# A change to a kernel

A Trainium2 kernel in raw Bass. Each change is traced through the code before it is run; then its result is given, and at the end why.

## The inputs

From the reference program:

~~~python
kernel_name = 'mk_gnn_preln_d2_gnn_r64_6399ad'
_drawn_inputs = setup_inputs
def setup_inputs(seed: int=0):
    np.random.seed(seed)
    _w = jnp.asarray
    def _rec_inputs():
        import jax
        import jax.numpy as jnp
        _gk = jax.random.key(seed)
        x = -0.0008691 + 1 * jax.random.normal(jax.random.fold_in(_gk, 1), (100000, 128), jnp.float32)
        _s = jax.random.randint(jax.random.fold_in(_gk, 2), (12500,), 0, 100000, jnp.int32)
        _d = jax.random.randint(jax.random.fold_in(_gk, 3), (12500,), 0, 100000, jnp.int32)
        _loop = jnp.arange(100000, dtype=jnp.int32)
        src = jnp.concatenate([_s, _d, _loop])
        dst = jnp.concatenate([_d, _s, _loop])
        _o = jnp.argsort(dst, stable=True)
        src = src[_o]
        dst = dst[_o]
        return (x, src, dst)
    x, src, dst = _rec_inputs()
    def _L0_gnn_setup():
        import jax, jax.numpy as jnp
        import numpy as np
        N = 10000
        E = 10000
        D_IN = 128
        D_OUT = 128
        key = jax.random.key(seed)
        k1, k2, k3, k4, k5, k6 = jax.random.split(key, 6)
        x = jax.random.normal(k1, (N, D_IN), dtype=jnp.float32)
        edge_index = jax.random.randint(k2, (2, E), 0, N, dtype=jnp.int64)
        s = 1.0 / np.sqrt(D_IN)
        W_self = jax.random.uniform(k3, (D_OUT, D_IN), jnp.float32, -s, s)
        b_self = jax.random.uniform(k4, (D_OUT,), jnp.float32, -s, s)
        W_neigh = jax.random.uniform(k5, (D_OUT, D_IN), jnp.float32, -s, s)
        b_neigh = jax.random.uniform(k6, (D_OUT,), jnp.float32, -s, s)
        return {'x': x, 'edge_index': edge_index, 'W_self': W_self, 'b_self': b_self, 'W_neigh': W_neigh, 'b_neigh': b_neigh}
    _L0_gnn_all = _L0_gnn_setup()
    _L0_gnn_in = {k: v for k, v in _L0_gnn_all.items() if k in ('W_self', 'b_self', 'W_neigh', 'b_neigh')}
    del _L0_gnn_all
    def _L1_gnn_setup():
        import jax, jax.numpy as jnp
        import numpy as np
        N_NODES = 100000
        N_EDGES = 9375
        D_FEAT = 128
        key = jax.random.key(seed)
        k1, k2 = jax.random.split(key)
        x = jax.random.normal(k1, (N_NODES, D_FEAT), dtype=jnp.float32)
        edge_index = jax.random.randint(k2, (2, N_EDGES), 0, N_NODES, dtype=jnp.int64)
        return {'x': x, 'edge_index': edge_index}
    _L1_gnn_all = _L1_gnn_setup()
    _L1_gnn_in = {k: v for k, v in _L1_gnn_all.items() if k in ()}
    del _L1_gnn_all
    return {'x': x, 'src': src, 'dst': dst, 'L0_gnn_W_self': _L0_gnn_in['W_self'], 'L0_gnn_b_self': _L0_gnn_in['b_self'], 'L0_gnn_W_neigh': _L0_gnn_in['W_neigh'], 'L0_gnn_b_neigh': _L0_gnn_in['b_neigh']}
def setup_inputs(seed=0):
    import zlib
    import numpy as np
    out = dict(_drawn_inputs(seed))
    spreads = {}
    factors = {}
    for name, (base, spread) in spreads.items():
        noise = np.random.default_rng([zlib.crc32(name.encode()), seed]).standard_normal(out[name].shape)
        drawn = base * np.exp(spread * noise) if base else spread * noise
        out[name] = jnp.asarray(drawn.astype(out[name].dtype))
    for name, factor in factors.items():
        out[name] = (out[name] * factor).astype(out[name].dtype)
    return out
~~~

## The kernel

This version passes the check below. Parts that the changes do not touch are left out, as marked.

~~~python
from contextlib import ExitStack
import concourse.bass as bass
from concourse import mybir
f32 = mybir.dt.float32
bf16 = mybir.dt.bfloat16
i32 = mybir.dt.int32
ALU = mybir.AluOpType
ACT = mybir.ActivationFunctionType
AX = mybir.AxisListType
P = 128
D = 128
BT = 8
GT = 4
PAIRS = BT // 2
ROWS = BT + PAIRS
DRAWS = 3
ROWS1 = BT + DRAWS
HALF = 32
XW = 132
SLOTS = 64
RING = (10, 9)
EARLY = 6
# ... lines 23 to 36 stand in the diff
WIN = 208
LOOKED = 200
def padded_sizes(n, e):
    nodes = -(-n // (BT * P)) * (BT * P)
    edges = -(-e // P) * P
    assert edges - e <= nodes - n
    return nodes, edges, edges - e
def window_sizes(edges):
    per = -(-edges // (SAMPLE * P))
    return per, -(-(SAMPLE * P * per + WIN) // WIN) * WIN
def gnn(nc, x, src, dst, w_self, b_self, w_neigh, b_neigh, samples, pairs, out, loops):
    N, E = x.shape[0], src.shape[0]
    assert N < 1 << SHIFT and N % (BT * P) == 0 and dst.shape[0] == E + 1
    NB = N // (BT * P)
    NT = NB * BT
    ITERS = [(NB - GATHER_AHEAD - 1) // r for r in RING]
    ER = P
    EC = E // ER
    assert ER * EC == E
    TP = 112
    TB = NT // TP
    assert TP * TB == NT
    PER, REACH = window_sizes(E)
    LAST_SAMPLE = float(P * PER - 1)
    GROUP_BLOCKS = TP // BT
    COLS = GROUP_BLOCKS * PAIRS
    CHECKS = 8
# ... lines 64 to 70 stand in the diff
    COUNT_AT, SUM_AT = 87, 90
    NO_LINK = float(1 << 26)
    TOP = float(P << SHIFT)
    NG = N // P
    def first(i, n):
        return isinstance(i, int) and i < n
    def place(l, turn, off):
        return turn * RING[l] + off, off % RING[l], turn + off // RING[l] + 1
    def landed(l, s, turn, off):
        before = 16 * PAIRS * len(range(s, NB, RING[0])) if l else 0
        return before + 16 * (PAIRS, DRAWS)[l] * place(l, turn, off)[2]
    def there(l, turn, off):
# ... lines 83 to 88 stand in the diff
                step(0, off)
            return
        for off in range(-GATHER_AHEAD, RING[l]):
            step(0, off)
        with eng.Fori(1, ITERS[l]) as turn:
            for off in range(RING[l]):
                step(turn, off)
        for off in range(ITERS[l] * RING[l], NB + LAG[0]):
            step(0, off)
# ... lines 98 to 104 stand in the diff
                q = slice(SLOTS * a, SLOTS * a + SLOTS)
                yield (table[q, :, n0:n1].rearrange("p j n -> p n j"),
                       banks[k][q, 0:BT * (n1 - n0)].rearrange("p (n a j) -> p n a j", a=2, j=PAIRS)[:, :, a, :])
    def either(eng, fast, general):
        eng.wait_ge(s_flag, 1)
        with eng.If(eng.value_load(flag[0:1, 0:1], min_val=0, max_val=1)):
            fast()
        with eng.Else():
# ... lines 113 to 117 left out
    with ctx:
# ... lines 119 to 122 left out
        def sem(name):
            return ctx.enter_context(nc.semaphore(name))
# ... lines 125 to 132 left out
        brow = sb("brow", [1, 2, D])
        bsum = sb("bsum", [1, 2, D])
        bpart = sb("bpart", [1, 3, GT, D], bf16)
        bias3 = sb("bias3", [P, GT * D], bf16)
        ones3 = sb("ones3", [P, P], bf16)
        parts1 = sb("parts1", [P, BT], bf16)
        es = sb("es", [ER, EC], i32)
        ed = sb("ed", [ER, EC], i32)
# ... lines 141 to 157 left out
        fillrow = sb("fillrow", [P, PAIRS, NB])
# ... lines 159 to 165 left out
        work = sb("work", [P, TB * EC])
        SRC = sb("SRC", [P, PAIRS, NB + max(LOT)], i32)
        DL = sb("DL", [P, PAIRS, NB])
        DISL = sb("DISL", [P, PAIRS, NB])
        held = sb("held", [P, 3, PAIRS, NB])
        moved = sb("moved", [P, 3, PAIRS, NB])
        joint = sb("joint", [P, 2, NB])
        DL1 = sb("DL1", [P, PAIRS, NB])
        SRC1 = sb("SRC1", [P, DRAWS, NB + max(LOT)], i32)
# ... lines 175 to 177 left out
        assert 3 * EC + 3 * NT <= (max(RING) - EARLY) * SLOT
        en = late[0:ER, 0:EC].bitcast(i32)
        part = late[0:ER, EC:3 * EC].bitcast(i32).rearrange("p (k c) -> p k c", k=2)
        starts, passed, hot = (late[:, 3 * EC + NT * k:3 * EC + NT * (k + 1)] for k in range(3))
# ... lines 182 to 193 left out
        sizes = (HR[0] * BT * XW, HT * 2 * GT * P, 2 * 2 * GT * P)
        area = sb("area", [P, max(sum(sizes), 9 * (EC + P) // 2)])
# ... lines 196 to 199 left out
        PADDED = -(-EC // P) * P
        of_edges = area[:, 0:9 * PADDED // 2].bitcast(bf16).rearrange("p (k c) -> p k c", k=9)
        digits = of_edges[:, 0:6, :].rearrange("p (e k) c -> p e k c", e=2)
        facts = of_edges[:, 6:9, :]
# ... lines 204 to 223 left out
        def gen(w, dt=f32):
            v = work[:, g_at[0]:g_at[0] + w]
            g_at[0] += w
            assert g_at[0] <= TB * EC
# ... lines 228 to 236 left out
        p_T = [ps(f"p_T{g}", [P, GT * P]) for g in range(2)]
        p_O = [ps(f"p_O{k}", [P, GT * P]) for k in range(BANKS)]
# ... lines 239 to 258 left out
        s_edges = sem("edges_loaded")
        s_part = sem("digit_cut")
        s_w = sem("weights_loaded")
# ... lines 262 to 266 left out
        s_win = [sem(f"window_gathered{g}") for g in range(TB)]
        s_wT = sem("weights_transposed")
        s_wcopied = sem("weights_copied")
        s_facts = sem("edge_facts_ready")
        s_digits = sem("digits_ready")
        s_prod = sem("check_products_ready")
        s_prod_read = sem("check_products_read")
        s_codes = sem("codes_doubled")
        s_codeT = sem("codes_turned")
# ... lines 276 to 281 stand in the diff
        s_half = sem("half_of_products_done")
        s_moved = sem("links_moved")
        s_tab1 = sem("second_tables_ready")
        s_sums = sem("row_sums_ready")
        s_total = sem("totals_ready")
        s_total_read = sem("totals_read")
        s_flag = sem("flag_ready")
        s_blank = sem("bias_rows_blank")
# ... lines 290 to 330 left out
        def _(sp):
            sp.dma_start(S8[:, :], samples).then_inc(s_samples, 16)
            sp.dma_start(wraw[:, 0, :], w_self).then_inc(s_w, 16)
            sp.dma_start(wraw[:, 1, :], w_neigh).then_inc(s_w, 16)
            sp.dma_start(brow[0:1, 0, :], b_self.rearrange("(a n) -> a n", a=1)).then_inc(s_w, 16)
            sp.dma_start(brow[0:1, 1, :], b_neigh.rearrange("(a n) -> a n", a=1)).then_inc(s_w, 16)
            sp.dma_start(es[:, :], src.rearrange("(r c) -> r c", c=EC)).then_inc(s_edges, 16)
            sp.dma_start(ed[:, :], dst[0:E].rearrange("(r c) -> r c", c=EC)).then_inc(s_edges, 16)
            sp.dma_start(en[:, :], dst[1:E + 1].rearrange("(r c) -> r c", c=EC)).then_inc(s_edges, 16)
            def load(l, turn, off):
                i, s, _ = place(l, turn, off)
                source, w = ((x, D), (x1_table, XW))[l]
                sp.dma_start(X[:, s, 0:BT * w],
                             source[bass.ds(i * (BT * P), BT * P), :].rearrange("(p j) d -> p (j d)", p=P)
                             ).then_inc(x_loaded[s], 16)
            def store(l, turn, off):
                i, s, _ = place(l, turn, off)
                target, w = ((x1_table, XW), (out, D))[l]
                sp.dma_start(target[bass.ds(i * (BT * P), BT * P), :].rearrange("(p j) d -> p (j d)", p=P),
                             Y[l][:, off % HR[l], 0:BT * w]).then_inc(stored[l][off % HR[l]], 16)
            def step(l, turn, off):
                old = off - LAG[l]
                if not there(l, turn, old):
                    return
                sp.wait_ge(y_ready[l], place(l, turn, old)[0] + 1)
# ... lines 356 to 361 stand in the diff
            sp.wait_ge(s_blank, 1)
            for k in range(3):
# ... lines 364 to 370 stand in the diff
            def move_links(k):
                if k == MOVE_AT:
                    sp.wait_ge(s_held, 1)
                for n, (to, of, j) in enumerate(moves()):
                    if MOVE_AT + n // 4 == k:
                        for t in range(2):
                            sp.dma_start(moved[to, t, slot_of(of), :], held[of, t, j, :]).then_inc(s_moved, 16)
            def step0(turn, off):
                step(0, turn, off)
                move_links(off)
            schedule(0, sp, step0)
            for s in range(HR[0]):
                sp.wait_ge(stored[0][s], 16 * len(range(s, NB, HR[0])))
            def fast():
                for s in range(RING[1]):
                    load(1, 0, s)
                schedule(1, sp, lambda turn, off: step(1, turn, off))
                for s in range(HR[1]):
                    sp.wait_ge(stored[1][s], 16 * len(range(s, NB, HR[1])))
            def general():
                sp.wait_ge(g_clean, 1)
                for k, table in enumerate((sum_out, sum_in)):
                    with sp.Fori(0, NB) as i:
                        sp.dma_start(table[bass.ds(i * (BT * P), BT * P), :].rearrange("(p j) d -> p (j d)", p=P),
                                     g_zero).then_inc(g_zeroed, 16)
                    sp.wait_ge(g_zeroed, 16 * NB * (k + 1))
                for r, source, sums, target, w in ((2, x, sum_out, x1_table, XW), (4, x1_table, sum_in, out, D)):
                    sp.wait_ge(gs["put"][r - 1], 16 * EC)
                    def tile(n, r0):
                        v = D if r == 2 else XW
                        if not first(n, 1):
                            sp.wait_ge(gs["put"][r], 16 * n)
                        sp.dma_start(g_rows[:, 0:v], source[bass.ds(r0, P), 0:v]).then_inc(gs["got"][r], 16)
                        sp.dma_start(g_own, sums[bass.ds(r0, P), :]).then_inc(gs["got"][r], 16)
                        sp.dma_start(g_in, sum_in[bass.ds(r0, P), :]).then_inc(gs["got"][r], 16)
                        sp.wait_ge(gs["new"][r], n + 1)
                        sp.dma_start(target[bass.ds(r0, P), :], g_y[:, 0:w]).then_inc(gs["put"][r], 16)
                    tile(0, 0)
                    with sp.Fori(1, NG) as n:
                        tile(n, n * P)
                    sp.wait_ge(gs["put"][r], 16 * NG)
            either(sp, fast, general)
        @block.gpsimd
        def _(pool):
# ... lines 415 to 421 left out
            pool.wait_ge(s_const, 4)
            nc.gpsimd.affine_select(out=ident[:, :], in_=ident[:, :], compare_op=ALU.not_equal, fill=1.0,
                                    base=0, pattern=[[-1, P]], channel_multiplier=1).then_inc(s_const, 1)
            nc.gpsimd.iota(iota_n[:, :], pattern=[[1, P]], base=0, channel_multiplier=0,
                           allow_small_or_imprecise_dtypes=True).then_inc(s_const, 1)
            nc.gpsimd.iota(fillrow[:, :, :], pattern=[[2, PAIRS], [BT * P, NB]], base=0, channel_multiplier=BT,
                           allow_small_or_imprecise_dtypes=True).then_inc(s_const, 1)
            def window(b):
# ... lines 430 to 435 stand in the diff
            pool.wait_ge(s_ptr, len(LOOKUPS))
            for b in range(len(LOOKUPS[0]), TB):
                window(b)
            nc.gpsimd.iota(iota_2[:, 0:DRAWS, :], pattern=[[0, DRAWS], [1, P]], base=0, channel_multiplier=0,
                           allow_small_or_imprecise_dtypes=True).then_inc(s_const, 1)
            nc.gpsimd.iota(iota_2[:, DRAWS:PAIRS, :], pattern=[[0, 1], [1, P]], base=P, channel_multiplier=0,
                           allow_small_or_imprecise_dtypes=True).then_inc(s_const, 1)
            pool.wait_ge(s_pad, 1)
            def stage(l, turn, off):
                i, s, _ = place(l, turn, off)
                n = min(LOT[l], NB - i) if isinstance(i, int) else LOT[l]
                if not first(i, RING[l]):
                    pool.wait_ge(st_ready[l], i - RING[l] + LOT[l])
# ... lines 449 to 452 left out
                nc.gpsimd.tensor_copy(IDX[:, s:s + n, 0:(PAIRS, DRAWS)[l]],
                                      (SRC, SRC1)[l][:, :, bass.ds(i, n)].rearrange("p k b -> p b k")
                                      ).then_inc(idx_staged[l], 1)
            def may_gather(l, turn, off):
# ... lines 457 to 463 left out
                pool.wait_ge(idx_staged[l], turn * (RING[l] // LOT[l]) + off // LOT[l] + 1)
                pool.sem_inc(idx_seen[l], 1)
            def last_row(turn, off):
# ... lines 467 to 474 left out
                nc.gpsimd.tensor_scalar(h, row(0, s, r), scale[:, s, r:r + 1], shift[:, s, r:r + 1],
                                        ALU.mult, ALU.add).then_inc(row_scaled, 1)
# ... lines 477 to 479 left out
            def factors(turn, off):
                i, s, uses = place(1, turn, off)
                uses = uses + len(range(s, NB, RING[0]))
# ... lines 483 to 490 left out
                nc.gpsimd.tensor_tensor(factor[:, s, BT:ROWS1], got(s)[:, 0:DRAWS, D], moved[:, 2, 0:DRAWS, bass.ds(i, 1)
                                                                                           ].rearrange("p k b -> p (k b)"),
                                        ALU.mult).then_inc(factored, 1)
            def step(l, turn, off):
                if l == 0 and there(l, turn, off + 1):
                    last_row(turn, off + 1)
                if l == 1 and there(l, turn, off + 2):
                    if first(place(1, turn, off + 2)[0], 1):
# ... lines 499 to 505 stand in the diff
                    stage(l, turn, off + 1)
                if not there(l, turn, off):
                    return
                may_gather(l, turn, off)
                table, w = ((x, D), (x1_table, XW))[l]
                for k in range((PAIRS, DRAWS)[l]):
                    nc.gpsimd.indirect_dma_start(
                        got(s)[:, k, 0:w], None, table,
                        bass.IndirectOffsetOnAxis(ap=IDX[:, s, k:k + 1], axis=0)).then_inc(gathered[s], 16)
            stage(0, 0, 0)
            schedule(0, pool, lambda turn, off: step(0, turn, off))
            def fast():
                for s in range(HR[0]):
                    pool.wait_ge(stored[0][s], 16 * len(range(s, NB, HR[0])))
# ... lines 520 to 522 left out
            def general():
                pool.wait_ge(g_zeroed, 16 * 2 * NB)
                for r, table, sums in ((0, x, sum_out), (1, None, sum_in), (3, x1_table, sum_in)):
# ... lines 526 to 547 left out
                    with pool.Fori(1, EC) as c:
                        lot(c)
                    pool.wait_ge(gs["put"][r], 16 * EC)
            either(pool, fast, general)
        @block.scalar
        def _(act):
            def digit(n):
                act.wait_ge(s_part, n + 1)
                nc.scalar.activation(digits[:, n // 3, n % 3, 0:EC], part[:, n % 2, :], ACT.Copy, bias=1.0
                                     ).then_inc(s_digits, 1)
            def take_codes(g):
                act.wait_ge(s_codeT, g + 1)
                if g > 0:
                    act.wait_ge(s_tab, g)
                for a in range(2):
                    q = slice(SLOTS * a, SLOTS * a + SLOTS)
                    last = nc.scalar.activation(codeT[q, :, :].rearrange("p j n -> p n j"),
                                                turned(g)[q, :].rearrange("p (n a j) -> p n a j", a=2, j=PAIRS)[:, :, a, :],
                                                ACT.Copy, bias=TOP, scale=-1.0)
                last.then_inc(s_coded, 1)
# ... lines 568 to 577 stand in the diff
                act.wait_ge(st_ready[l], i + 1)
                n = (ROWS, ROWS1)[l]
                nc.scalar.activation(sd[:, s, 0:n], ST[:, s, 0:n, 2], ACT.Sqrt, bias=eps[:, 0:1], scale=1.0 / D
                                     ).then_inc(sd_ready[l], 1)
            def normalise(l, turn, off, rows):
                i, s, _ = place(l, turn, off)
                y = off % HR[l]
                if rows[0] == 0:
# ... lines 586 to 598 left out
            def spill_h(turn, off, g):
# ... lines 600 to 602 left out
                    act.wait_ge(prod_ready[g], i - HT + 1)
                nc.scalar.copy(hT[:, off % HT, g, :], p_T[g][:, :]).then_inc(hT_sb, 1)
            def spill_a(turn, off, g):
                i, _, _ = place(0, turn, off)
                act.wait_ge(aT_ps, i + 1)
                nc.scalar.copy(aT[:, off % 2, g, :], p_T[g][:, :]).then_inc(aT_sb, 1)
            def root_degrees(turn, off):
                i, _, _ = place(0, turn, off)
# ... lines 611 to 617 stand in the diff
                if there(0, turn, off):
                    spill_h(turn, off, 0)
                    spill_h(turn, off, 1)
                if there(0, turn, off - 1):
                    root_degrees(turn, off - 1)
                if starting:
                    for i in due(off, ROOT_AHEAD):
                        root(0, turn, i)
# ... lines 626 to 644 left out
            for o, i in table_parts(DISL, banks_dis):
                last = nc.scalar.copy(o, i)
# ... lines 647 to 652 left out
            def general():
                for r, n in ((0, EC), (2, NG), (3, EC)):
# ... lines 655 to 665 left out
        def _(pe):
# ... lines 667 to 671 left out
                                    ).then_inc(s_codeT, 1)
            pe.wait_ge(s_const, 5)
            pe.wait_ge(s_w, 64)
            nc.tensor.transpose(p_O[2][:, 0:D], wraw[:, 0, :], ident[:, :]).then_inc(s_wT, 1)
            nc.tensor.transpose(p_O[2][:, D:2 * D], wraw[:, 1, :], ident[:, :]).then_inc(s_wT, 1)
            pe.wait_ge(s_hot, 1)
            for b in range(TB):
                last = nc.tensor.matmul(found(b), hot[:, TP * b:TP * b + TP], S8f[:, :], start=True, stop=True)
# ... lines 680 to 686 stand in the diff
            for m, (left, right) in enumerate(pairs_of):
                for c in range(0, PADDED, P):
                    other = ones3[:, :] if right is None else right[:, c:c + P]
                    last = nc.tensor.matmul(product(m), left[:, c:c + P], other, start=(c == 0), stop=(c == PADDED - P))
            last.then_inc(s_prod, 1)
            pe.wait_ge(s_wcopied, 1)
            pe.wait_ge(s_bias, 48)
            def transpose_h(turn, off, g):
# ... lines 695 to 697 left out
                for j in range(GT):
                    last = nc.tensor.matmul(p_T[g][:, P * j:P * j + P], H[0][:, off % HR[0], GT * g + j, :], ident[:, :],
                                            start=(j == 0), stop=False, is_transpose=True, skip_group_check=True)
                last.then_inc(hT_ps, 1)
            def aggregate(turn, off):
# ... lines 703 to 717 left out
                for j in range(GT):
                    for g in range(2):
                        q = slice(SLOTS * g, SLOTS * g + SLOTS)
                        nc.tensor.matmul(p_T[g][:, P * j:P * j + P], H[0][q, p, BT + j, :], SEL[0][q, p, j, :],
                                         start=False, stop=(j == GT - 1), skip_group_check=True)
# ... lines 723 to 733 left out
            def neighbours(turn, off, g):
# ... lines 735 to 741 left out
                for j in range(GT):
# ... lines 743 to 746 left out
            def selves(turn, off, g):
# ... lines 748 to 751 left out
                for j in range(GT):
                    c = slice(P * j, P * j + P)
                    last = nc.tensor.matmul(out0(off, g)[:, c], hT[:, off % HT, g, c], wsT[:, :],
                                            start=False, stop=(j == GT - 1), skip_group_check=True)
                last.then_inc(prod_ready[g], 1)
            def step0(turn, off):
# ... lines 758 to 770 left out
                if off == NB:
                    pe.wait_ge(s_dis2, 1)
                    pe.wait_ge(prod_used[1], NB - 2)
                    pe.wait_ge(sdeg_ready, NB)
# ... lines 775 to 781 left out
            def step1(turn, off):
# ... lines 783 to 788 left out
                for half in range(2):
# ... lines 790 to 792 left out
                    for draw, part_of, col in ((0, 0, half), (1, 1, 2 + half), (2, 2, half), (2, 3, 2 + half)):
                        for g in range(2):
                            q = slice(HALF * (2 * half + g), HALF * (2 * half + g) + HALF)
                            last = nc.tensor.matmul(outs1[p][g][:, P * col:P * col + P], SEL[1][q, p, part_of, :],
                                                    H[1][q, p, BT + draw, :], start=False,
# ... lines 798 to 802 left out
            def general():
                for g in range(2):
                    pe.wait_ge(prod_used[g], NB)
                pe.wait_ge(s_disl, 1)
                nc.tensor.matmul(p_n[0][:, 0:2 * D], ones[0:1, :], brow[0:1, :, :].rearrange("p a b -> p (a b)"),
                                 start=True, stop=True).then_inc(g_ord, 1)
                for r in (0, 1, 3):
# ... lines 810 to 820 left out
                    with pe.Fori(1, EC) as c:
# ... lines 822 to 837 left out
        def _(dve):
# ... lines 839 to 847 left out
            def done(ins):
                wait_steps(counted(ins))
            V.memset(ones3[:, :], 1.0)
            V.memset(of_edges[:, :, EC:PADDED], 0.0).then_inc(s_facts, 1)
            dve.wait_ge(s_samples, 16)
            V.tensor_copy(S8f[:, 0:PER], S8[:, 0:PER])
            done(V.tensor_copy(next8[:, :], S8[:, PER:PER + 1]))
            dve.wait_ge(s_const, 3)
            done(V.tensor_scalar(passed, starts, S8f[:, 0:1], None, ALU.is_gt))
            V.scalar_tensor_tensor(hot, starts, next8[:, 0:1], passed, ALU.is_le, ALU.mult).then_inc(s_hot, 1)
# ... lines 858 to 863 stand in the diff
                for b in LOOKUPS[n]:
                    last = V.tensor_scalar(seen[:, :], found(b)[:, 0:PER], start[:, b:b + 1], None, ALU.is_lt, ALU.add,
                                           accum_out=cnt_in[:, b:b + 1])
                    if b != LOOKUPS[n][-1]:
                        done(last)
                done(last)
                for b in LOOKUPS[n]:
                    last = V.scalar_tensor_tensor(ptr_f[:, b:b + 1], cnt_in[:, b:b + 1], -1.0, found(b)[:, PER:PER + 1],
                                                  ALU.add, ALU.add)
                done(last)
                done(V.tensor_scalar(ptr_f[:, c], ptr_f[:, c], 0.0, LAST_SAMPLE, ALU.max, ALU.min))
                V.tensor_scalar(ptr_i[:, c], ptr_f[:, c], float(2 * SAMPLE), None, ALU.mult).then_inc(s_ptr, 1)
            def cut_digit(n):
                e, k = divmod(n, len(CUTS))
                if n >= 2:
# ... lines 879 to 888 stand in the diff
                V.tensor_tensor(mark[:, 0, :], w[:, 0:LOOKED, 0], w[:, 0:LOOKED, 1], ALU.is_equal)
                done(V.tensor_tensor(mark[:, 1, :], w[:, 0:LOOKED, 0], w[:, 1:LOOKED + 1, 0], ALU.not_equal))
                done(V.tensor_tensor(mark[:, 2, :], mark[:, 0, :], mark[:, 1, :], ALU.mult))
                done(V.scalar_tensor_tensor(mark[:, 0, :], w[:, 0:LOOKED, 0], start[:, b:b + 1], mark[:, 2, :],
                                            ALU.is_lt, ALU.max))
            def code_links(b):
                w = win[:, b, :].rearrange("p (n k) -> p n k", k=2)
                V.tensor_scalar(wd[:, :], w[:, 0:LOOKED, 0], end[:, b:b + 1], -float(1 << SHIFT), ALU.subtract, ALU.mult)
                done(V.scalar_tensor_tensor(mark[:, 1, :], mark[:, 0, :], -NO_LINK, w[:, 0:LOOKED, 1], ALU.mult, ALU.subtract))
                done(V.tensor_tensor(wd[:, :], wd[:, :], mark[:, 1, :], ALU.add))
            def draw(b, r):
                done(V.max(codes[:, b, 8 * r:8 * r + 8], wd[:, :]))
                if 8 * r + 8 < SLOTS:
                    done(V.match_replace(wd[:, :], codes[:, b, 8 * r:8 * r + 8], wd[:, :], -1.0))
# ... lines 903 to 909 left out
            def decode(g):
# ... lines 911 to 917 left out
                done(V.tensor_tensor(picked[:, 0, :, :], decoded[:, 1, :, :], decoded[:, 2, :, :], ALU.add))
                V.scalar_tensor_tensor(picked[:, 1, :, :], DL[:, :, c], float(P), fillrow[:, :, c], ALU.is_ge, ALU.mult)
                done(V.tensor_tensor(picked[:, 2, :, :], decoded[:, 3, :, :], picked[:, 0, :, :], ALU.add))
                V.scalar_tensor_tensor(SRC[:, :, c], picked[:, 2, :, :], float(N - 1), picked[:, 1, :, :], ALU.min, ALU.add
                                       ).then_inc(s_tab, 1)
            def hold_links():
                dve.wait_ge(s_tab, TB)
                done(V.tensor_scalar(held[:, 2, :, :], DL[:, :, :], float(P), None, ALU.is_lt))
                V.scalar_tensor_tensor(held[:, 0, :, :], DL[:, :, :], 1.0, held[:, 2, :, :], ALU.add, ALU.mult)
                V.tensor_tensor(held[:, 1, :, :], SRC[:, :, 0:NB], held[:, 2, :, :], ALU.mult).then_inc(s_held, 1)
            def join_links(part_of):
                if part_of == 0:
                    dve.wait_ge(s_moved, 16 * 2 * 4 * PAIRS)
                    V.tensor_scalar(DL1[:, 0:2, :], moved[:, 0, 0:2, :], -1.0, None, ALU.add)
                    V.tensor_scalar(joint[:, 0, :], moved[:, 0, 3, :], 0.0, float(P), ALU.is_gt, ALU.mult)
                    done(V.tensor_tensor(joint[:, 1, :], moved[:, 0, 2, :], moved[:, 0, 3, :], ALU.add))
                    for k in (2, 3):
                        last = V.scalar_tensor_tensor(DL1[:, k, :], joint[:, 1, :], -1.0, joint[:, 0, :], ALU.add, ALU.add)
                    done(last)
                if part_of == 1:
                    V.scalar_tensor_tensor(held[:, 2, 0:DRAWS, :], DL1[:, 0:DRAWS, :], 0.0, fillrow[:, 0:DRAWS, :],
                                           ALU.is_lt, ALU.mult)
                    done(V.tensor_tensor(moved[:, 1, 2, :], moved[:, 1, 2, :], moved[:, 1, 3, :], ALU.add))
                    done(V.tensor_scalar(moved[:, 1, 0:DRAWS, :], moved[:, 1, 0:DRAWS, :], float(N - 1), None, ALU.min))
                    V.tensor_tensor(SRC1[:, :, 0:NB], moved[:, 1, 0:DRAWS, :], held[:, 2, 0:DRAWS, :], ALU.add
                                    ).then_inc(s_tab1, 1)
# ... lines 944 to 959 stand in the diff
                    last = V.tensor_tensor(diag[:, 4 * h:4 * h + 4, :], p_O[3 + h][:, :].rearrange("p (a b) -> p a b", a=4),
                                           ident[:, :].rearrange("p (a n) -> p a n", a=1).to_broadcast([P, 4, P]), ALU.mult)
                last.then_inc(s_prod_read, 1)
            def add_products():
                dve.wait_ge(s_prod_read, 1)
                done(V.tensor_reduce(sums[:, :], diag[:, :, :], AX.X, ALU.add))
                V.tensor_copy(rowsum[:, 0:2], sums[:, 0:2])
                done(V.tensor_tensor(rowsum[:, 3:6], sums[:, 2:5], sums[:, 5:8], ALU.subtract))
            def count_full():
                done(V.tensor_scalar(cnt_in[:, :], codes[:, :, SLOTS - 1], 1.0, None, ALU.is_ge))
                done(V.tensor_reduce(rowsum[0:TP, 2:3], cnt_in[:, :], AX.X, ALU.add))
# ... lines 971 to 977 left out
            def read_totals():
# ... lines 979 to 982 left out
                done(V.scalar_tensor_tensor(verdict[0:1, 0, :], verdict[0:1, 0, :], 1024.0, verdict[0:1, 1, :],
                                            ALU.mult, ALU.add))
            def judge():
                done(V.tensor_tensor(verdict[0:1, 0, :], verdict[0:1, 0, :], verdict[0:1, 2, :], ALU.not_equal))
                done(V.tensor_reduce(bad[0:1, :], verdict[0:1, 0, :], AX.X, ALU.add))
                V.tensor_scalar(flag[0:1, :], bad[0:1, :], 0.0, None, ALU.is_equal).then_inc(s_flag, 1)
            flat = [t[:, :, :].rearrange("p b n -> p (b n)") for t in (roots, again, upto)]
            def links_of(part_of):
                if part_of == 0:
                    done(V.tensor_scalar(upto[:, :, :], codes[:, :, :], 0.0, -1.0, ALU.max, ALU.mult))
                    done(V.tensor_scalar(dli[:, :, :], upto[:, :, :], TOP, None, ALU.add))
                if part_of == 1:
                    done(V.tensor_scalar(dli[:, :, :], dli[:, :, :], SHIFT, None, ALU.arith_shift_right))
                    V.memset(again[:, :, 0:1], 0.0)
                    done(V.tensor_tensor(again[:, :, 1:SLOTS], dli[:, :, 1:SLOTS], dli[:, :, 0:SLOTS - 1], ALU.is_equal))
                if part_of == 2:
                    done(V.tensor_tensor_scan(flat[0], flat[1], ones_row[:, :], 0.0, ALU.mult, ALU.add))
# ... lines 1000 to 1007 left out
                if part_of == 6:
                    for a, to, of in ((0, slice(0, SLOTS), slice(0, SLOTS)), (1, slice(0, HALF), slice(0, HALF)),
                                      (1, slice(HALF, SLOTS), slice(SLOTS - 1, HALF - 1, -1))):
                        last = V.scalar_tensor_tensor(dis2[:, :, a, to], codes[:, :, of], 0.0, again[:, :, of],
                                                      ALU.is_gt, ALU.mult)
                    last.then_inc(s_dis2, 1)
            def beside(k):
                for g, at in BEGIN.items():
                    r = k - at
                    if r == 0:
                        marks(g)
                    if r == 1:
                        code_links(g)
                    if 2 <= r < 10:
                        draw(g, r - 2)
                    if r == 10:
# ... lines 1024 to 1045 stand in the diff
                        V.memset(made(0, s)[:, :, D:XW], 0.0)
                if k == COUNT_AT:
                    count_full()
                if k == COUNT_AT + 1:
                    cut_sums()
                if k == SUM_AT:
                    read_totals()
                if k == SUM_AT + 1:
                    judge()
                if k >= RUNS_AT:
                    links_of(k - RUNS_AT)
                if k == MASK_AT:
                    hold_links()
                if k >= JOIN_AT:
# ... lines 1060 to 1081 stand in the diff
            V.memset(rowsum[:, :], 0.0)
            V.memset(verdict[0:1, 3, :], 0.0)
            done(V.memset(verdict[0:1, 2, :], 0.0))
            V.memset(verdict[0:1, 2, 1:2], float(loops))
# ... lines 1086 to 1092 stand in the diff
                    uses = uses + len(range(s, NB, RING[0]))
                dve.wait_ge(x_loaded[s], uses * 16)
                for r in range(0, ROWS, 2):
                    if r == BT:
                        dve.wait_ge(gathered[s], landed(l, s, turn, off))
                    pair = own(l, s)[:, r:r + 2, 0:D] if r < BT else got(s)[:, r - BT:r - BT + 2, 0:D]
                    last = V.bn_stats(ST[:, s, r:r + 2, :].rearrange("p r k -> p (r k)"),
                                      pair.rearrange("p r c -> p c r"))
# ... lines 1101 to 1106 left out
            def select(l, turn, off):
# ... lines 1108 to 1112 left out
                V.tensor_tensor(SEL[l][:, off % HR[l], :, :],
                                iota_n[:, :].rearrange("p (a n) -> p a n", a=1).to_broadcast([P, PAIRS, P])
                                if l == 0 else iota_2[:, :, :],
                                (DL, DL1)[l][:, :, bass.ds(i, 1)].to_broadcast([P, PAIRS, P]),
                                ALU.is_equal).then_inc(sel_ready[l], 1)
# ... lines 1118 to 1129 left out
            def scaled(turn, off, g):
# ... lines 1131 to 1133 left out
                bank = out0(off, g)[:, :].rearrange("p (a b) -> p a b", a=GT)
                V.tensor_tensor(bank, bank, rc[:, off % 2, g:BT:2].rearrange("p (a b) -> p a b", b=1).to_broadcast([P, GT, P]),
                                ALU.mult).then_inc(n_scaled[g], 1)
            def added(turn, off, g):
# ... lines 1138 to 1142 left out
                V.tensor_tensor(made(0, y)[:, GT * g:GT * g + GT, 0:D], out0(off, g)[:, :].rearrange("p (a b) -> p a b", a=GT),
                                own(0, s)[:, GT * g:GT * g + GT, 0:D], ALU.add).then_inc(prod_used[g], 1)
# ... lines 1145 to 1155 left out
            def finish1(turn, off, g):
                i, s, _ = place(1, turn, off)
                y = off % HR[1]
                if g == 0:
                    if first(i, HR[1]):
                        for k in range(HR[0]):
                            dve.wait_ge(stored[0][k], 16 * len(range(k, NB, HR[0])))
# ... lines 1163 to 1165 left out
                last = V.scalar_tensor_tensor(made(1, y)[:, g:BT:2, :], outs1[y][g][:, :].rearrange("p (a b) -> p a b", a=GT),
                                              0.0, own(1, s)[:, g:BT:2, 0:D], ALU.max, ALU.add)
                if g == 1:
                    last.then_inc(y_ready[1], 1)
            def step0(turn, off):
                this, last, before = (there(0, turn, off - k) for k in range(1, 4))
                if last:
                    scaled(turn, off - 2, 1)
                if before:
# ... lines 1175 to 1181 stand in the diff
                    stats(0, turn, i)
                if before:
                    added(turn, off - 3, 1)
                    dis(turn, off - 3)
                if starting:
                    for i in due(off, ROOT_AHEAD):
                        inverse(0, turn, i)
                for i in due(off, SHIFT_AHEAD):
# ... lines 1190 to 1196 left out
                else:
                    for i in due(off, ROOT_AHEAD):
# ... lines 1199 to 1215 left out
            def fast():
                dve.wait_ge(s_moved, 16 * 3 * 4 * PAIRS)
                V.tensor_tensor(moved[:, 2, 2, :], moved[:, 2, 2, :], moved[:, 2, 3, :], ALU.add).then_inc(s_tab1, 1)
                schedule(1, dve, step1)
            def general():
# ... lines 1221 to 1228 left out
                for nodes in (es, ed):
                    then(V.tensor_scalar(g_place, nodes[:, :], P - 1, 3, ALU.bitwise_and, ALU.logical_shift_left))
                    then(V.tensor_scalar(g_tile, nodes[:, :], 7, BT - 1, ALU.arith_shift_right, ALU.bitwise_and))
                    then(V.tensor_tensor(g_place, g_place, g_tile, ALU.add))
                    then(V.tensor_scalar(nodes[:, :], nodes[:, :], (1 << SHIFT) - BT * P, None, ALU.bitwise_and))
                    then(V.tensor_tensor(nodes[:, :], nodes[:, :], g_place, ALU.add))
# ... lines 1235 to 1238 left out
                def norm(r, c, rows, by):
# ... lines 1240 to 1245 left out
                    then(V.tensor_scalar(g_t1[V_, :], g_rows[V_, 0:D], g_mv[V_, 0:1], g_rs[V_, :], ALU.subtract, ALU.mult))
                    then(V.tensor_scalar(g_h[V_, :], g_t1[V_, :], 0.0, by, ALU.max, ALU.mult))
                def lot(r, c):
                    key, other = ((es, ed), (ed, es), None, (ed, es))[r]
# ... lines 1250 to 1256 left out
                    V.tensor_scalar(g_same[0:ER, 0:ER], p_c[0:ER, 0:ER], g_keyf[0:ER, :], None, ALU.is_equal
# ... lines 1258 to 1265 left out
                    V.tensor_tensor(g_new[0:ER, :], p_s[0][0:ER, 0:XW], g_acc[0:ER, :], ALU.add
                                    ).then_inc(gs["new"][r], 1)
                    dve.wait_ge(gs["put"][r], 16 * c + 16)
                def tile(r, n):
                    dve.wait_ge(gs["got"][r], 48 * n + 48)
                    if r == 4:
                        then(V.tensor_scalar(g_t1, g_own[:, 0:D], g_rows[:, D:D + 1], 0.0, ALU.mult, ALU.max))
                        V.tensor_tensor(g_y[:, 0:D], g_rows[:, 0:D], g_t1, ALU.add).then_inc(gs["new"][r], 1)
# ... lines 1274 to 1284 left out
                    then(V.tensor_tensor(g_t1, p_s[1][:, 0:D], g_t1, ALU.add))
                    then(V.scalar_tensor_tensor(g_t1, g_t1, g_c[:, 3:4], g_rows[:, 0:D], ALU.mult, ALU.add))
                    then(V.tensor_tensor(g_t2, p_s[0][:, 0:D], g_bs, ALU.add))
                    V.tensor_tensor(g_y[:, 0:D], g_t1, g_t2, ALU.add)
                    dve.wait_ge(gs["keys"][r], n + 1)
                    then(V.reciprocal(g_c[:, 0:1], g_c[:, 2:3]))
                    V.scalar_tensor_tensor(g_y[:, D:D + 1], g_in[:, D:D + 1], 0.0, g_c[:, 0:1], ALU.is_gt, ALU.mult
                                           ).then_inc(gs["new"][r], 1)
                for r in range(5):
                    step_of, n = (tile, NG) if r in (2, 4) else (lot, EC)
# ... lines 1295 to 1338 left out
~~~

## The check

Each version is built for the chip and then run in the instruction-level simulator with its race detector on. The run must end, and the outputs must be finite and agree with the reference within bounds. A version can fail by a data race, a semaphore race, a deadlock, NaN or inf, wrong values, a read of memory that it has not written, or a refusal by the build. The simulator fills memory that was never written with NaN and refuses most reads of bytes that still belong to an earlier tile.

## Change 1, to the kernel above

~~~diff
--- before.py
+++ after.py
@@ -23,14 +23,15 @@
 HR = (2, 3)
 HT = 5
 BANKS = 5
-LOT = (5, 3)
+LOT = (2, 3)
 LAG = (3, 1)
 MID = 7
 GATHER_AHEAD = 6
 STATS_AHEAD = 4
 ROOT_AHEAD = 3
 SHIFT_AHEAD = 2
-START_AHEAD = (1, 1, 1, 1, 2, 2, 2, 3, 3, 3)
+START_AHEAD = (1,) * 12 + (2,) * 10 + (3,) * 10
+STARTING = 20
 EPS = 1e-5
 SHIFT = 17
 SAMPLE = 8
@@ -64,7 +65,7 @@
     CUTS = (0, 6, 12)
     PRODUCTS = ((0, 1), (1, 2), (0, 2), (1, 0), (2, 1), (2, 0))
     LOOKUPS = (range(0, 2), range(2, TB))
-    BEGIN = {2: 3, 3: 17, 4: 31, 5: 45, 6: 58}
+    BEGIN = {2: 7, 3: 20, 4: 33, 5: 46, 6: 59}
     assert all(BEGIN[g] + 13 <= (GROUP_BLOCKS * g // LOT[0] - 1) * LOT[0] + LOT[0] - 1 - GATHER_AHEAD for g in BEGIN)
     RUNS_AT = 73
     MASK_AT, MOVE_AT, JOIN_AT = 73, 76, 84
@@ -83,6 +84,8 @@
         return not isinstance(turn, int) or 0 <= turn * RING[l] + off < NB
     def due(k, ahead):
         return [i for i in range(NB) if i - min(ahead, (START_AHEAD + (ahead,) * NB)[i]) == k]
+    def gathered_in(k):
+        return due(k + GATHER_AHEAD - STATS_AHEAD, STATS_AHEAD)
     def schedule(l, eng, step):
         if l == 0:
             for off in range(-GATHER_AHEAD, NB + LAG[0]):
@@ -98,7 +101,7 @@
     def group_of(i):
         return min(i, NB - 1) // GROUP_BLOCKS
     def joins_at(k):
-        return 1 if k == 2 else next((g for g in BEGIN if BEGIN[g] + 11 == k), None)
+        return 1 if k == 5 else next((g for g in BEGIN if BEGIN[g] + 11 == k), None)
     def table_parts(table, banks):
         for k, (n0, n1) in enumerate(((0, 4 * GROUP_BLOCKS), (4 * GROUP_BLOCKS, NB))):
             for a in range(2):
@@ -276,6 +279,7 @@
         s_coded = sem("codes_copied")
         s_bpart = sem("bias_parts_ready")
         s_bias = sem("bias_placed")
+        s_bsum = sem("bias_rests_ready")
         s_tab = sem("group_tables_ready")
         s_pad = sem("table_end_cleared")
         s_held = sem("links_held")
@@ -356,6 +360,7 @@
                 if there(l, turn, old + RING[l]):
                     load(l, turn, old + RING[l])
                 store(l, turn, old)
+            sp.wait_ge(s_win[0], 16)
             for s in range(EARLY):
                 load(0, 0, s)
             sp.wait_ge(s_bpart, 3)
@@ -364,7 +369,7 @@
                 sp.dma_start(bias3[k:k + 1, :], bpart[0:1, k, :, :].rearrange("p a b -> p (a b)")
                              ).then_inc(s_bias, 16)
             sp.wait_ge(s_found, 2)
-            sp.wait_ge(s_facts, 2)
+            sp.wait_ge(s_facts, 4)
             sp.wait_ge(s_digits, 2 * len(CUTS))
             for s in range(EARLY, RING[0]):
                 load(0, 0, s)
@@ -430,6 +435,12 @@
                 nc.gpsimd.indirect_dma_start(
                     win[:, b, :], None, pairs.rearrange("(r c) -> r c", c=2 * WIN),
                     bass.IndirectOffsetOnAxis(ap=ptr_i[:, b:b + 1], axis=1)).then_inc(s_win[b], 16)
+            pool.wait_ge(s_w, 64)
+            nc.gpsimd.tensor_tensor(bsum[0:1, 0, :], brow[0:1, 0, :], brow[0:1, 1, :], ALU.add).then_inc(s_bsum, 1)
+            for k in range(2):
+                pool.wait_ge(s_bpart, k + 1)
+                nc.gpsimd.tensor_tensor(bsum[0:1, (k + 1) % 2, :], bsum[0:1, k % 2, :], bpart[0:1, k, 0, :], ALU.subtract
+                                        ).then_inc(s_bsum, 1)
             pool.wait_ge(s_ptr, 1)
             for b in LOOKUPS[0]:
                 window(b)
@@ -499,7 +510,8 @@
                         pool.wait_ge(s_tab1, 2)
                         pool.sem_inc(idx_seen[1], 1)
                     factors(turn, off + 2)
-                gathers(l, turn, off + GATHER_AHEAD)
+                for i in gathered_in(off) if l == 0 else (off + GATHER_AHEAD,):
+                    gathers(l, turn, i)
             def gathers(l, turn, off):
                 i, s, _ = place(l, turn, off)
                 if there(l, turn, off + 1) and (off + 1) % LOT[l] == 0 and not (first(turn, 1) and off < 0):
@@ -568,10 +580,12 @@
             act.wait_ge(s_wT, 2)
             nc.scalar.copy(wsT[:, :], p_O[2][:, 0:D])
             nc.scalar.copy(wnT[:, :], p_O[2][:, D:2 * D]).then_inc(s_wcopied, 1)
-            digit(0)
-            digit(1)
+            for k in range(3):
+                act.wait_ge(s_bsum, k + 1)
+                nc.scalar.copy(bpart[0:1, k, :, :], bsum[0:1, k % 2, :].rearrange("p (j d) -> p j d", j=1
+                                                                                  ).to_broadcast([1, GT, D])).then_inc(s_bpart, 1)
             take_codes(0)
-            for n in range(2, 2 * len(CUTS)):
+            for n in range(2 * len(CUTS)):
                 digit(n)
             def root(l, turn, off):
                 i, s, _ = place(l, turn, off)
@@ -611,7 +625,7 @@
                 act.wait_ge(counts_read, i + 1)
                 nc.scalar.activation(sdeg[:, off % HT, :], p_c[:, 0:BT], ACT.Sqrt).then_inc(sdeg_ready, 1)
             def step0(turn, off):
-                starting = off < len(START_AHEAD)
+                starting = off < STARTING
                 if not starting:
                     for i in due(off, ROOT_AHEAD):
                         root(0, turn, i)
@@ -680,7 +694,7 @@
                 if b in (LOOKUPS[0][-1], TB - 1):
                     last.then_inc(s_found, 1)
             turn_codes(0)
-            pe.wait_ge(s_facts, 2)
+            pe.wait_ge(s_facts, 4)
             pe.wait_ge(s_digits, 2 * len(CUTS))
             pairs_of = [(facts[:, 0, :], None), (facts[:, 1, :], facts[:, 2, :])]
             pairs_of += [(digits[:, 0, f, :], digits[:, 1, g, :]) for f, g in PRODUCTS]
@@ -858,6 +872,8 @@
             V.tensor_scalar(end[:, :], start[:, :], float(P), None, ALU.add)
             V.memset(eps[:, :], EPS)
             V.memset(bias3[:, :], 0.0).then_inc(s_blank, 1)
+            V.memset(SRC1[:, :, NB:], 0)
+            V.memset(SRC[:, :, NB:], 0).then_inc(s_pad, 1)
             def point(n):
                 c = slice(LOOKUPS[n][0], LOOKUPS[n][-1] + 1)
                 dve.wait_ge(s_found, n + 1)
@@ -879,10 +895,9 @@
                     dve.wait_ge(s_digits, n - 1)
                 V.tensor_scalar(part[:, n % 2, :], (es, ed)[e][:, :], CUTS[k], 63, ALU.arith_shift_right,
                                 ALU.bitwise_and).then_inc(s_part, 1)
-            def compare_edges():
-                V.tensor_tensor(facts[:, 0, 0:EC], ed[:, :], en[:, :], ALU.is_gt)
-                V.tensor_tensor(facts[:, 1, 0:EC], ed[:, :], en[:, :], ALU.not_equal)
-                V.tensor_tensor(facts[:, 2, 0:EC], ed[:, :], es[:, :], ALU.is_equal).then_inc(s_facts, 1)
+            def compare_edges(n):
+                op = (ALU.is_gt, ALU.not_equal, ALU.is_equal)[n]
+                V.tensor_tensor(facts[:, n, 0:EC], ed[:, :], (en, en, es)[n][:, :], op).then_inc(s_facts, 1)
             def marks(b):
                 w = win[:, b, :].rearrange("p (n k) -> p n k", k=2)
                 dve.wait_ge(s_win[b], 16)
@@ -944,16 +959,6 @@
                 if part_of == 2:
                     done(V.tensor_tensor(joint[:, 1, :], moved[:, 0, 2, :], joint[:, 0, :], ALU.mult))
                     done(V.tensor_reduce(rowsum[:, 6:7], joint[:, 1:2, :], AX.X, ALU.add))
-            def split_bias():
-                dve.wait_ge(s_w, 64)
-                done(V.tensor_tensor(bsum[0:1, 0, :], brow[0:1, 0, :], brow[0:1, 1, :], ALU.add))
-                for k in range(3):
-                    a, b = bsum[0:1, k % 2, :], bsum[0:1, (k + 1) % 2, :]
-                    V.tensor_copy(bpart[0:1, k, :, :], a.rearrange("p (j d) -> p j d", j=1).to_broadcast([1, GT, D])
-                                  ).then_inc(s_bpart, 1)
-                    dve.wait_ge(s_bpart, k + 1)
-                    if k < 2:
-                        done(V.tensor_tensor(b, a, bpart[0:1, k, 0, :], ALU.subtract))
             def read_products():
                 dve.wait_ge(s_prod, 1)
                 for h in range(2):
@@ -1024,22 +1029,21 @@
                         double(g)
                     if r == 13:
                         decode(g)
-                if k == -4:
+                if k == -1:
                     marks(1)
-                if k == -3:
+                if k == 0:
+                    read_products()
                     code_links(1)
                     draw(1, 0)
-                if -2 <= k <= 0:
-                    draw(1, 2 * k + 5)
-                    draw(1, 2 * k + 6)
-                if k == 1:
+                if 1 <= k < 4:
+                    draw(1, 2 * k - 1)
+                    draw(1, 2 * k)
+                if k == 4:
                     draw(1, 7)
                     double(1)
-                if k == 3:
+                if k == 6:
                     decode(1)
-                if k == -1:
-                    read_products()
-                if k == 4:
+                if k == 8:
                     add_products()
                 if k == 0:
                     for s in range(HR[0]):
@@ -1060,22 +1064,19 @@
                     join_links(k - JOIN_AT)
             point(0)
             point(1)
-            dve.wait_ge(s_edges, 48)
-            cut_digit(0)
-            cut_digit(1)
             marks(0)
             code_links(0)
             for r in range(SLOTS // 8):
                 draw(0, r)
             double(0)
-            cut_digit(2)
+            dve.wait_ge(s_edges, 48)
+            cut_digit(0)
             dve.wait_ge(s_const, 7)
             decode(0)
-            V.memset(SRC1[:, :, NB:], 0)
-            V.memset(SRC[:, :, NB:], 0).then_inc(s_pad, 1)
-            for n in range(3, 2 * len(CUTS)):
+            for n in range(1, 2 * len(CUTS)):
                 cut_digit(n)
-            compare_edges()
+                if n < 4:
+                    compare_edges(n - 1)
             V.memset(parts1[:, :], 1.0 / P)
             V.memset(ones[:, :], 1.0)
             V.memset(ones_row[:, :], 1.0)
@@ -1086,7 +1087,6 @@
             done(V.memset(halves[:, :], 0.0))
             V.memset(halves[0:SLOTS, 0:1], 1.0)
             done(V.memset(halves[SLOTS:P, 1:2], 1.0))
-            split_bias()
             def stats(l, turn, off):
                 i, s, uses = place(l, turn, off)
                 if l == 1:
@@ -1175,7 +1175,7 @@
                     added(turn, off - 3, 0)
                 if this:
                     inverse_counts(turn, off - 1)
-                starting = off < len(START_AHEAD)
+                starting = off < STARTING
                 if not starting:
                     beside(off)
                 for i in due(off, STATS_AHEAD):
~~~

### Trace

1. The hunks in order.
 - Constants: `LOT[0]` goes 5 to 2, `START_AHEAD` becomes 32 long, and `STARTING = 20` is new.
 - `BEGIN` becomes {7, 20, 33, 46, 59}.
 - `gathered_in` is new, and `joins_at` uses 5 in place of 2.
 - `s_bsum` is a new semaphore.
 - SP waits `s_win[0]` before the early loads, and `s_facts` 4 in place of 2.
 - Pool computes the bias rests into `bsum`.
 - Pool gathers by `gathered_in`.
 - ACT writes `bpart`, and `take_codes(0)` precedes all digits.
 - `starting` compares with 20 on ACT and DVE.
 - PE waits `s_facts` 4.
 - The pad memsets of `SRC`/`SRC1` with `s_pad` move early.
 - `compare_edges(n)` is split in three.
 - `split_bias` is removed.
 - The `beside` times of group 1 and of the products move.
 - The order of the DVE start-up changes.

2. Sizes. N is padded to 98 × 1024, so NB = 98, NT = 784, TB = 7 and GROUP_BLOCKS = 14. E = 125056 and EC = 977. `max(LOT)` falls from 5 to 3, so `SRC` and `SRC1` have 101 columns. Layer 0 stages `min(2, 98 - i)`, at most column 97. Layer 1's lots of 3 starting at 96 end at 99. No access leaves the tables.

3. The BEGIN assertion with LOT 2: g=2 gives 20 <= 13·2+1-6 = 21; g=3 gives 33 <= 35; g=4 gives 46 <= 49; g=5 gives 59 <= 63; g=6 gives 72 <= 77. It holds. `RUNS_AT` 73 still follows decode(6) at 72.

4. Is every block gathered once? `gathered_in(k)` is `due(k + 2, 4)`. Blocks 0..11 fall at step i-3, 12..21 at i-4, 22..31 at i-5, and the rest at i-6. Step 8 takes 11 and 12, step 17 takes 21 and 22, step 26 takes 31 and 32, and step 91 takes 97. Order ascends and nothing is missed.

5. Staging: `stage(i)` comes from `gathers(i-1)` when i is even. It waits `st_ready[0] >= i - 8`, so stats of block i-9 are done. Those waited for gathers through block i-9, so both IDX slots being overwritten (blocks i-10, i-9) have been consumed. `idx_staged` is expected at `turn*5 + off//2 + 1` = off//2 + 1, which matches one increment per stage.

6. Are group tables ready? stage(14) comes with gathers(13) at Pool step 9, while decode(1) is at DVE step 6. stage(28) comes with gathers(27) at step 22, decode(2) at 20. stage(42) is at step 35, decode(3) at 33. No circular wait appears.

7. `s_pad` used to follow decode(0) and now precedes it. Does `stage(0,0,0)` still wait for `SRC` columns 0..1? The waits of `stage` after `st_ready` are left out. `group_of` clamps to NB-1 and decode increments `s_tab` for each group including 0, so a counted table wait exists to be used; no printed line shows the first read unordered. This stays a residual risk.

8. Bias chain. Pool writes `bsum` row 0 after `s_w` 64, which is all four DMAs, and increments `s_bsum` to 1. ACT waits 1, writes `bpart[0]`, `s_bpart` = 1. Pool waits 1, reads row 0 and `bpart[0]`, writes row 1. ACT waits 2 and writes `bpart[1]`. Pool waits 2 and overwrites row 0, whose ACT reader finished before `s_bpart` 1. ACT waits 3 and reads row 0. The Pool read-after-write on `bsum` passes through ACT's semaphore, as the Trainium skill's GPSIMD page demands where cores differ. All operands are SBUF, legal for Pool and ACT, and start at partition 0. SP still waits `s_bpart` 3 and `s_blank` before the `bias3` copies.

9. Start-up deadlock? ACT waits `s_wT` 2, PE needs `s_const` 5, and Pool produced that before the bias work. Pool then reaches `s_ptr` 1 and the windows. SP waits `s_win[0]` 16 after all weight and edge loads have been issued, so nothing upstream needs the delayed X loads. ACT `take_codes(0)` needs PE `turn_codes(0)`, which needs DVE `double(0)`, issued before `cut_digit(0)`. `decode(0)` then needs ACT's codes, not digits. `cut_digit(2)` waits `s_digits` 1, and digits follow `take_codes(0)`. The chain drains.

10. `s_facts`: the memset gives 1, and `compare_edges(0..2)` at n = 1, 2, 3 gives 4. SP and PE both wait 4. `part[:, n % 2]` is rewritten only after `s_digits >= n-1`. `es`, `ed`, `en` are first read after `s_edges` 48. The X slots from 6 up, which hold `en`, `part` and `hot`, are loaded only after `s_found` 2, `s_facts` 4 and `s_digits` 6. Pool gathers block 6 at step 3, after `last_row` of block 4, which depends on DVE steps past `read_products`. That closes the overlay.

11. `read_products` moves to the end of step 0. The memset of `made(0, s)`, in the same `area` as `of_edges`, comes later in the same call and so after the wait on `s_prod`. Could PE overwrite `p_O[3]` first? The bank map `out0` is left out. ACT in step 1 runs `root_degrees(0)`, waiting `counts_read` 1. The printed ACT order puts `spill_h` and `root_degrees` ahead of later work; if, as the names suggest, that count comes from DVE step 1, a block 1 product that needs ACT's later `aT` follows `read_products`. No early overwrite is shown.

12. Group 1: double at 4, joins at 5, decode at 6 keeps the spacing 1, 2, 3 of before. Draws: 0 at step 0, then (1,2), (3,4), (5,6), then 7 at step 4; all eight rounds run. Groups then touch at spacing 13, decode(2) before marks(3) at step 20, both on DVE in that code order. `add_products` at 8 waits `s_prod_read`, and its result is needed only at 87 or so.

13. The transition at step 20. Blocks 23..31 have ahead 3, so both stats(23) and root(23) fall in step 20, while the non-starting order puts `root` first on ACT. Does DVE need ACT step 20 before `stats`? DVE first runs `scaled(18, 1)`, `added(17, 0)`, `inverse_counts(19)` and `beside(20)`. decode(2) needs codes copied at ACT step 18. `root_degrees` waits `counts_read`, which suggests that DVE's count comes first and not the reverse. `spill_h(20)` reuses `p_T`, so `spill_a(19)` must already be in step 19, and the products of blocks 18 and 17 can run without ACT step 20. PE's step order is left out. The printed lines show no cycle; inverse(23) lies after stats in the else branch.

14. Steps below 20 keep `root` after `spill_h` and `root_degrees`, with ahead 1 or 2 as the order for early blocks allows. Pool's `last_row(off + 1)` needs block off+1, gathered at step off-2 at the latest.

15. Removed waits: DVE no longer waits `s_w` or `s_bpart`, and no printed DVE line reads the weights or `bpart`. Arithmetic is unchanged: the same subtraction and the same bf16 rounding by a copy.

16. Weighing: no certain fault appears. The riskiest new access is ACT's `root(23)` ahead of same-step work, closed as far as printed by DVE's `stats` needing only earlier ACT steps; next come the earlier `s_pad` and the moved product read. A hang would be the leading failure if the hidden order disagreed. The forecast is a pass.

Verdict before the run: it passes the check (chance of passing: 73 in 100).

### Result

The version passed the check. It also gave the right result on a Trainium2 chip.

## Why change 1 passed

A near version deadlocked:

~~~text
DeadlockException: Deadlock detected!
simulate(): machine quiescent with 7 timeline(s) still parked — deadlock:
  Core 0: DVE waits for an instruction of its own.
  The program has branches, so an instruction said to be still to come may never run.
  Core 0: DVE is stuck at I-14072 (TensorScalarPtr, kernel.py:1128): roots_inverted0 (Sem172) is 11 and must be >= 12. DVE I-14082 (Reciprocal, kernel.py:1106) would add 1, but comes 6 instructions after this wait, on the same engine; 86 more instructions would add to it.
[cut]
~~~

From that version to this one:

~~~diff
--- before.py
+++ after.py
@@ -32,5 +32,5 @@
 SHIFT_AHEAD = 2
 START_AHEAD = (1,) * 12 + (2,) * 10 + (3,) * 10
-STARTING = 10
+STARTING = 20
 EPS = 1e-5
 SHIFT = 17
~~~

The tightest place is the order on the vector queue of two jobs for one block: `inverse` raises `roots_inverted0`, and a later instruction of the `due(off, SHIFT_AHEAD)` work waits for it. While `starting`, `inverse` is issued before that loop; otherwise it stands in the `else` branch after it.

With the new `START_AHEAD`, blocks 0 to 11 have both due at step i-1, and blocks 12 to 21 both at i-2, so steps up to 19 need the `inverse`-first order. Block 22 is the first to have them apart: `inverse` at 19, the shift at 20. `STARTING = 20` covers exactly steps up to 19.

The near version had `STARTING = 10`. At step 10 block 11 had its shift first. The message fits: DVE stuck with `roots_inverted0` at 11 needing 12, while the Reciprocal that would raise it "comes 6 instructions after this wait, on the same engine". The shift's body is left out, so naming block 11's shift as the stuck TensorScalarPtr is likely, not printed. The rule, from the code and the message: an in-order queue cannot wait on its own later instruction. The near version on a chip is not run; this version gave the right result there.

The trace in hindsight. Step 13 came closest: it looked at the change of order at step 20 and noted that `inverse(23)` follows stats, but never compared `inverse` with the `due(off, SHIFT_AHEAD)` loop, which is the margin the near version missed.

Step 14 is false: "with ahead 1 or 2". Block 22 has ahead 3 and its root falls at step 19, also below 20.

Step 7 (`stage`'s table wait), step 11 (the bank map `out0`) and step 13 (PE's order, `counts_read`) rested on left-out lines or on what names suggest. The simulator pass shows no failure there in that run, and the chip's result was right, though that does not prove those orderings.

To carry over. When a change alters how far ahead blocks start and the step at which an issue order switches, list for each block the step of the producer and of the waiter on the same in-order queue. Check that every block with both in one step still falls under the order that issues the producer first.
